# A change to a kernel

A Trainium2 kernel in raw Bass. Each change is traced through the code before it is run; then its result is given, and at the end why.

## The inputs

From the reference program:

~~~python
kernel_name = 'mk_prb_d1_jaxref_r8_8197c9'
_drawn_inputs = setup_inputs
def setup_inputs(seed: int=0):
    np.random.seed(seed)
    _w = jnp.asarray
    def _L0_attn_setup():
        import jax, jax.numpy as jnp
        import numpy as np
        D_MODEL = 256
        H = 16
        D_K = D_MODEL // H
        key = jax.random.key(seed)
        ks = jax.random.split(key, 9)
        b, n, d = (2, 256, D_MODEL)
        s = 1.0 / np.sqrt(d)
        return {'x': jax.random.normal(ks[0], (b, n, d), jnp.float32), 'Wq': jax.random.normal(ks[1], (d, d), jnp.float32) * s, 'bq': jax.random.normal(ks[2], (d,), jnp.float32) * 0.01, 'Wk': jax.random.normal(ks[3], (d, d), jnp.float32) * s, 'bk': jax.random.normal(ks[4], (d,), jnp.float32) * 0.01, 'Wv': jax.random.normal(ks[5], (d, d), jnp.float32) * s, 'bv': jax.random.normal(ks[6], (d,), jnp.float32) * 0.01, 'Wo': jax.random.normal(ks[7], (d, d), jnp.float32) * s, 'bo': jax.random.normal(ks[8], (d,), jnp.float32) * 0.01}
    _L0_attn_in = _L0_attn_setup()
    def _L0_ffn_setup():
        import jax, jax.numpy as jnp
        import numpy as np
        H = 256
        E = 16
        K = 4
        I = 176
        IS = 176 * 2
        B, S = (1, 128)
        key = jax.random.key(seed)
        ks = jax.random.split(key, 9)
        scale = 0.02
        return {'hidden_states': jax.random.normal(ks[0], (B, S, H), dtype=jnp.float32), 'gate_w': jax.random.normal(ks[1], (E, H), dtype=jnp.float32) * scale, 'w_gate': jax.random.normal(ks[2], (E, H, I), dtype=jnp.float32) * scale, 'w_up': jax.random.normal(ks[3], (E, H, I), dtype=jnp.float32) * scale, 'w_down': jax.random.normal(ks[4], (E, I, H), dtype=jnp.float32) * scale, 'sw_gate': jax.random.normal(ks[5], (H, IS), dtype=jnp.float32) * scale, 'sw_up': jax.random.normal(ks[6], (H, IS), dtype=jnp.float32) * scale, 'sw_down': jax.random.normal(ks[7], (IS, H), dtype=jnp.float32) * scale}
    _L0_ffn_in = _L0_ffn_setup()
    _d = {'L0_attn_x': _L0_attn_in['x'], 'L0_attn_Wq': _L0_attn_in['Wq'], 'L0_attn_bq': _L0_attn_in['bq'], 'L0_attn_Wk': _L0_attn_in['Wk'], 'L0_attn_bk': _L0_attn_in['bk'], 'L0_attn_Wv': _L0_attn_in['Wv'], 'L0_attn_bv': _L0_attn_in['bv'], 'L0_attn_Wo': _L0_attn_in['Wo'], 'L0_attn_bo': _L0_attn_in['bo'], 'L0_ffn_gate_w': _L0_ffn_in['gate_w'], 'L0_ffn_w_gate': _L0_ffn_in['w_gate'], 'L0_ffn_w_up': _L0_ffn_in['w_up'], 'L0_ffn_w_down': _L0_ffn_in['w_down'], 'L0_ffn_sw_gate': _L0_ffn_in['sw_gate'], 'L0_ffn_sw_up': _L0_ffn_in['sw_up'], 'L0_ffn_sw_down': _L0_ffn_in['sw_down']}
    _x0 = _d['L0_attn_x']
    _d['L0_attn_x'] = jax.random.normal(jax.random.fold_in(jax.random.key(seed), 1), (4, 1024, 256), dtype=_x0.dtype)
    del _x0
    return _d
def setup_inputs(seed=0):
    import zlib
    import numpy as np
    out = dict(_drawn_inputs(seed))
    spreads = {}
    factors = {'L0_attn_bq': 64.0,
     'L0_attn_bk': 64.0,
     'L0_attn_bv': 36.409,
     'L0_attn_bo': 39.848,
     'L0_ffn_gate_w': 8.0,
     'L0_ffn_w_gate': 8.0,
     'L0_ffn_w_up': 8.0,
     'L0_ffn_w_down': 7.998,
     'L0_ffn_sw_gate': 2.907,
     'L0_ffn_sw_up': 2.878,
     'L0_ffn_sw_down': 2.875,
     'L0_attn_Wq': 3.5,
     'L0_attn_Wk': 3.512,
     'L0_attn_Wv': 2.761}
    for name, (base, spread) in spreads.items():
        noise = np.random.default_rng([zlib.crc32(name.encode()), seed]).standard_normal(out[name].shape)
        drawn = base * np.exp(spread * noise) if base else spread * noise
        out[name] = jnp.asarray(drawn.astype(out[name].dtype))
    for name, factor in factors.items():
        out[name] = (out[name] * factor).astype(out[name].dtype)
    return out
~~~

## The kernel

This version passes the check below. Parts that the changes do not touch are left out, as marked.

~~~python
from contextlib import ExitStack
import concourse.bass as bass
from concourse import mybir
F32 = mybir.dt.float32
F16 = mybir.dt.float16
BF16 = mybir.dt.bfloat16
I32 = mybir.dt.int32
U32 = mybir.dt.uint32
ALU = mybir.AluOpType
ACT = mybir.ActivationFunctionType
AX = mybir.AxisListType
P = 128
XS = 64.0
WS = 256.0
HS = 8.0
PASSES = [(0, 0), (0, 1), (1, 0)]
Q_TERMS = [0, 0, 0, 1, 1, 2]
K_TERMS = [0, 1, 2, 0, 1, 0]
MASKED = -1e30
LN_EPS = 1e-5
def token_mixer_with_experts(nc, x, wq, bq, wk, bk, wv, bv, wo, bo,
                             gate_w, w_gate, w_up, w_down, sw_gate, sw_up, sw_down, out):
    B, N, D = x.shape
    T = B * N
    E, _, I = w_gate.shape
    SH = sw_gate.shape[1] // I
    EW = E + SH
    H, DK = 16, D // 16
    TOPK = 4
    HC = D // P
    IP = I // 2
    TT = T // P
    CH = 512
    NCH = T // CH
    TPC = CH // P
    HG = H // 4
    NG = B * HG
    KT = N // P
    QC = N // CH
    UT = T * TOPK // P + E
    RS = UT * P
    STK = len(Q_TERMS) * DK
    STM = STK + 3
# ... lines 44 to 46 left out
    xrow_d = nc.dram_tensor("xrow_d", (T + P, 2 * D), F16).ap()
    xcol_d = nc.dram_tensor("xcol_d", (TT, P, 4 * P), F16).ap()
    q_d = nc.dram_tensor("q_d", (3, D, T), BF16).ap()
    k_d = nc.dram_tensor("k_d", (3, D, T), BF16).ap()
    v_d = nc.dram_tensor("v_d", (T, H, 2 * DK), F32).ap()
    slot_d = nc.dram_tensor("slot_d", (RS, 2), I32).ap()
    rsum_d = nc.dram_tensor("rsum_d", (2, 4, N), F32).ap()
    keep = ExitStack()
    with keep:
        def alloc(ctx):
            def sb(name, shape, dt=F32):
                return ctx.enter_context(nc.sbuf_tensor(name, shape, dt))
            def ps(name, shape, dt=F32):
                return ctx.enter_context(nc.psum_tensor(name, shape, dt))
            def sem(name):
                return ctx.enter_context(nc.semaphore(name))
            return sb, ps, sem
# ... lines 64 to 81 left out
        s.maskq, s.maskk, s.logits, s.entry, s.slot_i, s.tile_e, s.B, s.N = maskq, maskk, logits, entry, slot_i, tile_e, B, N
        s.D, s.T, s.E, s.I, s.SH, s.EW, s.H, s.DK = D, T, E, I, SH, EW, H, DK
        s.TOPK, s.HC, s.IP, s.TT, s.CH, s.NCH, s.TPC, s.HG = TOPK, HC, IP, TT, CH, NCH, TPC, HG
# ... lines 85 to 89 left out
class Kernel:
    pass
def wait_apart(eng, sem, value, passed):
    eng.wait_ge(sem, value)
    eng.sem_inc(passed, 1)
def weights_and_constants(nc, s):
    D, E, EW, I, IP, HC, HG, DK = s.D, s.E, s.EW, s.I, s.IP, s.HC, s.HG, s.DK
    with ExitStack() as ctx:
        sb, ps, sem = s.alloc(ctx)
        NB = 3
# ... lines 100 to 109 left out
        def sources(e):
            if e < E:
                g, u, d = s.w_gate[e], s.w_up[e], s.w_down[e]
            else:
                c = slice((e - E) * I, (e - E + 1) * I)
                g, u, d = s.sw_gate[:, c], s.sw_up[:, c], s.sw_down[c, :]
            return (g.rearrange("(c p) i -> p c i", p=P), u.rearrange("(c p) i -> p c i", p=P),
                    d.rearrange("(c p) n -> p c n", p=IP))
# ... lines 118 to 150 left out
        def _(act):
            for e in range(EW):
                n = e % NB
                act.wait_ge(gu_in[n], 48 * (e // NB + 1))
                act.activation(s.gu_w[:, e, 0].rearrange("p c (a i) -> p c a i", a=2), gu[:, n], ACT.Copy,
                               scale=WS).then_inc(hi_made, 1)
                act.activation(s.dn_w[:, e, 0], dn[:, n], ACT.Copy, scale=WS).then_inc(hi_made, 1)
# ... lines 158 to 168 left out
def normalise_and_project(nc, s):
    D, E, HC, H, DK, TT, TPC, CH, NCH = s.D, s.E, s.HC, s.H, s.DK, s.TT, s.TPC, s.CH, s.NCH
    MO = D // P
    with ExitStack() as ctx:
# ... lines 173 to 180 left out
        X = sb("X", [P, 2, TPC, D])
        XN = sb("XN", [P, 2, TPC, D])
        XR = sb("XR", [P, 2, TPC, 2, D], F16)
        XT = sb("XT", [P, 2, TPC, 2, HC, P], F16)
# ... lines 185 to 191 left out
        F = sb("F", [P, 4, CH])
        R1 = sb("R1", [P, 4, CH])
        F3 = sb("F3", [P, 4, 3, CH], BF16)
        V = sb("V", [P, TPC, H, 2 * DK])
# ... lines 196 to 206 left out
        turned = sem("turned"); xt_done = sem("xt_done")
# ... lines 208 to 211 left out
        block = ctx.enter_context(nc.Block())
        def load_x(eng, p, src):
            eng.dma_start(X[:, p], src.rearrange("(j p) d -> p j d", p=P)).then_inc(x_in[p], 16)
        @block.sync
        def _(sp):
# ... lines 217 to 256 left out
        def _(act):
# ... lines 258 to 263 left out
            with act.Fori(0, NCH // 2) as cc:
                for p in range(2):
# ... lines 266 to 273 left out
                    for j in range(TPC):
                        if j % 2 == 0:
                            act.wait_ge(turned, TPC * c + j + 2)
                        if j == 0:
                            act.wait_ge(xt_st, cc * 32)
# ... lines 279 to 296 left out
        def _(dve):
            def newton(c, i, ins):
                ins.then_inc(nw_done, 1)
                dve.wait_ge(nw_done, 4 * c + i + 1)
# ... lines 301 to 311 left out
            with dve.Fori(0, NCH // 2) as cc:
                for p in range(2):
# ... lines 314 to 320 left out
                    dve.wait_ge(aggr, TPC * (c + 1))
                    dve.tensor_scalar(re_[:, :], mv[:, :, 1], LN_EPS, None, ALU.add).then_inc(ve_done, 1)
                    dve.wait_ge(ve_done, c + 1)
                    dve.reciprocal(rv[:, :], re_[:, :]).then_inc(rv_done, 1)
# ... lines 325 to 350 left out
        def _(pe):
# ... lines 352 to 356 left out
            with pe.Fori(0, NCH // 2) as cc:
                for p in range(2):
                    c = cc * 2 + p
                    for j in range(TPC):
# ... lines 361 to 363 left out
                        for a in range(2):
                            for h in range(HC):
                                o = (a * HC + h) * P
                                last = pe.transpose(tp[j // 2][:, j % 2, o:o + P],
                                                    XR[:, p, j, a, h * P:(h + 1) * P], s.ident16[:, :])
                        last.then_inc(turned, 1)
                    pe.wait_ge(xt_done, TPC * (c + 1))
                    pe.wait_ge(lg_out, c)
# ... lines 372 to 377 left out
                    for i in range(4):
                        w, m = i // MO, i % MO
                        pe.wait_ge(f_done, 4 * c if i < 2 else 4 * c + i - 1)
                        n = 0
                        for a, b in PASSES:
# ... lines 383 to 397 left out
def route(nc, s):
    TT, E, TOPK, UT, RS = s.TT, s.E, s.TOPK, s.UT, s.RS
# ... lines 400 to 444 left out
        def per_token(t):
            return t[:, :].rearrange("p (t a) -> p t a", a=1).broadcast_to([P, TT, E])
# ... lines 447 to 466 left out
        def _(act):
            act.wait_ge(step, 2)
            act.activation(ex[:, :, :], sh[:, :, :], ACT.Exp).then_inc(expd, 1)
        @block.tensor
        def _(pe):
            pe.wait_ge(const, 1)
            pe.wait_ge(mm, 1)
            pe.matmul(rank_p[:, :, :], tri[:, :], chosen[:, :, :], start=True, stop=True).then_inc(mm, 1)
            pe.matmul(cnt_p[:, :, :], ones[:, :], chosen[:, :, :], start=True, stop=True).then_inc(mm, 1)
# ... lines 476 to 478 left out
            def then(ins):
                done[0] += 1
                ins.then_inc(step, 1)
                dve.wait_ge(step, done[0])
# ... lines 483 to 541 left out
def attention_and_experts(nc, s):
    D, N, B, H, DK, HG, NG, KT, QC, CH, TT = s.D, s.N, s.B, s.H, s.DK, s.HG, s.NG, s.KT, s.QC, s.CH, s.TT
    STK, STM = s.STK, s.STM
    E, SH, I, IP, HC, UT, TOPK, T = s.E, s.SH, s.I, s.IP, s.HC, s.UT, s.TOPK, s.T
    with ExitStack() as ctx:
# ... lines 547 to 550 left out
        PB = 3
# ... lines 552 to 554 left out
        nm = sb("nm", [4 * KT, 2, 3, P], BF16)
        nres = sb("nres", [4 * KT, P])
        oe = sb("oe", [P, QC, CH])
        sums = sb("sums", [P, 4 * N // P])
        recs = sb("recs", [P, 4 * N // P])
        rb = sb("rb", [P, QC, CH])
        OT = sb("OT", [P, HG, N])
        YA = sb("YA", [P, 2, D])
        slots = sb("slots", [P, UT, 2], I32)
        GB, AHEAD = 4, 2
        idx = sb("idx", [P, GB], I32)
        XG = sb("XG", [P, GB, 2, HC, P], F16)
        XC = sb("XC", [P, 2, 2, HC, P], F16)
        xs = sb("xs", [P, 2, D])
        nothing = sb("nothing", [P, D])
        th = sb("th", [P, I])
        sg = sb("sg", [P, I])
        hf = sb("hf", [P, I])
        h16 = sb("h16", [IP, 2, 2, 2, P], F16)
        Y = sb("Y", [P, 2, D])
# ... lines 575 to 585 left out
        PIECES = 38
        SU = TT * SH
        NV = SU + UT
        B0U = SU // HG
        BU = UT // (NG - HG)
        def max_pieces():
            out = []
            for t in range(KT):
                for k0 in range(0, (t + 1) * P, CH):
                    w = min(CH, (t + 1) * P - k0)
                    n = CH // w if w in (128, 256, 512) else 1
                    for h in range(0, 4, n):
                        out.append((t, k0, w, h, n))
            assert len(out) == PIECES
            return out
        def key_steps():
            return [(q, t, max(0, t * P - q * CH)) for q in range(QC) for t in range((q + 1) * CH // P)]
        def score_pieces():
            out = []
            for n, (q, t, q0) in enumerate(key_steps()):
                w = CH - q0
                m = CH // w if w in (128, 256, 512) else 1
                for h in range(0, 4, m):
                    out.append((n, h, m))
            assert len(out) == PIECES
            return out
        MAXP, STEPS, SCP = max_pieces(), key_steps(), score_pieces()
        NST = len(STEPS)
        MAX_FROM, MAX_TO = 3, 33
        TURN = 35
        RECIPS, FINISH, OUT0 = 4, 10, 12
        RT = HG * BU
        ADDS = RT + KT
        def next_pieces(n):
            a = (n - MAX_FROM) * PIECES // (MAX_TO - MAX_FROM)
            z = (n - MAX_FROM + 1) * PIECES // (MAX_TO - MAX_FROM)
            return range(max(0, min(a, PIECES)), max(0, min(z, PIECES)))
        def units_at(n, many):
            return [j for j in range(many) if j * (PIECES - 2) // many == n]
        def tiles_at(n):
            return [t for t in range(KT) if 14 + 3 * t == n]
        def added_before(b, k):
            return 1 + (b - 1) * ADDS + k + max(0, min(KT, k - 5))
        qk_in = [sem("qk_in0"), sem("qk_in1")]
        v_in = [sem("v_in0"), sem("v_in1")]
# ... lines 631 to 636 left out
        scattered = sem("scattered"); sl_in = sem("sl_in"); idx_done = sem("idx_done"); pool_passed = sem("pool_passed")
        xg_in = [sem(f"xg_in{i}") for i in range(GB)]; sp_passed = sem("sp_passed")
        xc_in = [sem("xc_in0"), sem("xc_in1")]; xs_in = [sem("xs_in0"), sem("xs_in1")]
        xp_done = sem("xp_done"); xc_done = sem("xc_done"); gu_done = sem("gu_done"); th_done = sem("th_done")
        sg_done = sem("sg_done"); hf_done = sem("hf_done"); hT_done = sem("hT_done"); hh_done = sem("hh_done"); hl_done = sem("hl_done")
        y_done = sem("y_done"); yo_done = sem("yo_done"); out_st = [sem("out_st0"), sem("out_st1")]; added = sem("added")
        block = ctx.enter_context(nc.Block())
        def over_batches(eng, batch):
            batch(0, True, False)
            with eng.Fori(1, B - 1) as b:
                batch(b, False, False)
            batch(B - 1, False, True)
        @block.gpsimd
        def _(pool):
            for b in range(2):
                pool.memset(part[:, b, 1], -3.0e38)
            pool.memset(nothing[:, :], 0.0).then_inc(a_const, 1)
            pool.wait_ge(a_const, 1)
            pool.dma_start(s.out[T:T + P, :], nothing[:, :]).then_inc(added, 16)
            for i in range(TT * TOPK):
                pool.indirect_dma_start(s.slot_d, bass.IndirectOffsetOnAxis(ap=s.slot_i[:, i:i + 1], axis=0),
                                        s.entry[:, i, :], None).then_inc(scattered, 16)
            pool.wait_ge(scattered, 16 * TT * TOPK)
            pool.dma_start(slots[:, :, :].rearrange("p u a -> p (u a)"),
                           s.slot_d.rearrange("(p u) a -> p (u a)", p=P)).then_inc(sl_in, 16)
            pool.wait_ge(sl_in, 16)
            def gather(r, q):
                at = slots[:, r, 0:1] if isinstance(r, int) else \
                    slots[:, bass.ds(r, 1), 0:1].rearrange("p o a -> p (o a)")
                pool.tensor_copy(idx[:, q:q + 1], at).then_inc(idx_done, 1)
                wait_apart(pool, idx_done, r + 1, pool_passed)
                pool.indirect_dma_start(XG[:, q].rearrange("p a c t -> p (a c t)"), None, s.xrow_d,
                                        bass.IndirectOffsetOnAxis(ap=idx[:, q:q + 1], axis=0)).then_inc(xg_in[q], 16)
            def scatter_add(b, k, r):
                wait_apart(pool, yo_done, r + TT + 1, pool_passed)
                wait_apart(pool, added, 16 * added_before(b, k), pool_passed)
                pool.indirect_dma_start(s.out, bass.IndirectOffsetOnAxis(ap=idx[:, k % GB:k % GB + 1], axis=0),
                                        Y[:, k % 2], None, compute_op=ALU.add).then_inc(added, 16)
            def add_attention(tile, t, adds):
                wait_apart(pool, ya_done, tile + 2, pool_passed)
                wait_apart(pool, added, 16 * adds, pool_passed)
                pool.dma_start(s.out[bass.ds(tile * P, P), :], YA[:, t % 2], accum_op=ALU.add).then_inc(added, 16)
            for r in range(AHEAD):
                gather(r, r % GB)
            for i in range(2):
                pool.wait_ge(out_st[i], 16 * TT // 2)
            def batch(b, last):
                for k in range(RT):
                    r = (b - 1) * RT + k
                    if not last or k + AHEAD < RT:
                        gather(r + AHEAD, (k + AHEAD) % GB)
                    scatter_add(b, k, r)
                    t = k - 5
                    if 0 <= t < KT:
                        add_attention((b - 1) * KT + t, t, added_before(b, k) + 1)
            with pool.Fori(1, B - 1) as b:
                batch(b, False)
            batch(B - 1, True)
            for t in range(KT):
                tile = (B - 1) * KT + t
                add_attention(tile, t, 1 + UT + tile)
            pool.wait_ge(added, 16 * (1 + UT + TT))
        @block.sync
        def _(sp):
            def load_group(b, hg, p):
                t0 = b * N
                for dst, src, terms in ((Ks, s.k_d, K_TERMS), (Qs, s.q_d, Q_TERMS)):
                    for n, a in enumerate(terms):
                        sp.dma_start(dst[n * DK:(n + 1) * DK, p],
                                     src[a, hg * 4 * DK:(hg + 1) * 4 * DK, bass.ds(t0, N)]
                                     .rearrange("(h r) t -> r h t", h=4)).then_inc(qk_in[p], 16)
                sp.dma_start(Vs[:, p].rearrange("p k h e -> p k (h e)"),
                             s.v_d[bass.ds(t0, N), 4 * hg:4 * hg + 4, :]
                             .rearrange("(k p) h e -> p k (h e)", p=P)).then_inc(v_in[p], 16)
            def send_max(g, p):
                sp.wait_ge(nm_done, g + 1)
                for a in range(3):
                    sp.dma_start(Qs[STK + a:STK + a + 1, p].rearrange("o h (t q) -> o (h t) q", q=P),
                                 nm[:, p, a, :]).then_inc(nm_in, 16)
            def send_sums(g, q2):
                sp.wait_ge(oe_done, QC * (g + 1))
                for h in range(4):
                    sp.dma_start(sums[32 * h:32 * h + 32, :],
                                 oe[32 * h + DK:32 * h + DK + 1].rearrange("o q (p c) -> o (q p) c", p=32 // QC))\
                        .then_inc(sums_in, 16)
                sp.wait_ge(rec_done, g + 1)
                sp.dma_start(s.rsum_d[q2].rearrange("h (p c) -> (h p) c", p=32), recs[:, :]).then_inc(rec_st, 16)
                wait_apart(sp, rec_st, 16 * (g + 1), sp_passed)
                for h in range(4):
                    sp.dma_start(rb[32 * h:32 * h + 32].rearrange("p q c -> p (q c)"),
                                 s.rsum_d[q2, h:h + 1, :].broadcast_to([32, N])).then_inc(rb_in, 16)
            def shared_tile(t):
                if t >= 2:
                    sp.wait_ge(gu_done, SH * (t - 1))
                sp.dma_start(XC[:, t % 2].rearrange("p a c t -> p (a c t)"), s.xcol_d[t]).then_inc(xc_in[t % 2], 16)
                if t >= 2:
                    sp.wait_ge(yo_done, t - 1)
                sp.dma_start(xs[:, t % 2], s.xf[t * P:(t + 1) * P, :]).then_inc(xs_in[t % 2], 16)
            def store_shared(t):
                sp.wait_ge(yo_done, t + 1)
                sp.dma_start(s.out[t * P:(t + 1) * P, :], Y[:, t % 2]).then_inc(out_st[t % 2], 16)
            def batch(b, first, last):
                for hg in range(HG):
                    g = b * HG + hg
                    p = hg % 2
                    if not (last and hg == HG - 1):
                        sp.wait_ge(pv_done, NST * g)
                        load_group(b if hg < HG - 1 else b + 1, (hg + 1) % HG, 1 - p)
                    if not (first and hg == 0):
                        send_sums(g - 1, 1 - p)
                    if first:
                        for j in range(B0U // SH):
                            t = hg * (B0U // SH) + j
                            store_shared(t)
                            if t + 2 < TT:
                                shared_tile(t + 2)
                    if not (last and hg == HG - 1):
                        send_max(g + 1, 1 - p)
            load_group(0, 0, 0)
            shared_tile(0)
            shared_tile(1)
            send_max(0, 0)
            over_batches(sp, batch)
            send_sums(NG - 1, 1)
            for i in range(2):
                sp.wait_ge(out_st[i], 16 * TT // 2)
        @block.tensor
        def _(pe):
            def max_piece(g, p, r, n):
                t, k0, w, h0, nh = MAXP[n]
                bank = smp[n % 2]
                if n == 0:
                    pe.wait_ge(qk_in[p], 16 * 12 * (r + 1))
                if not (isinstance(g, int) and PIECES * g + n < 2):
                    pe.wait_ge(red_done, PIECES * g + n - 1)
                for i in range(nh):
                    h = h0 + i
                    diag = k0 + w == (t + 1) * P
                    last = pe.matmul(bank[:, i * w:(i + 1) * w], Qs[0:STK, p, h, t * P:(t + 1) * P],
                                     Ks[0:STK, p, h, k0:k0 + w], start=True, stop=not diag)
                    if diag:
                        last = pe.matmul(bank[:, (i + 1) * w - P:(i + 1) * w], s.identb[:, :], s.maskq[:, :],
                                         start=False, stop=True)
                last.then_inc(smax_done, 1)
            def turn_max(g, p, turned, units):
                pe.wait_ge(rmax_done, g + 1)
                if turned is not None:
                    pe.wait_ge(xc_done, turned + 1)
                if units is not None:
                    pe.wait_ge(hl_done, units)
                pe.transpose(mxp, rmax[:, p, :], s.ident[:, :]).then_inc(mT_done, 1)
            def score_piece(g, p, n):
                st, h0, nh = SCP[n]
                q, t, q0 = STEPS[st]
                w = CH - q0
                bank = stp[n % 2]
                if n == 0:
                    pe.wait_ge(nm_in, 48 * (g + 1))
                if not (isinstance(g, int) and PIECES * g + n < 2):
                    pe.wait_ge(exp_done, PIECES * g + n - 1)
                for i in range(nh):
                    h = h0 + i
                    diag = t * P >= q * CH
                    last = pe.matmul(bank[:, i * w:(i + 1) * w], Ks[:, p, h, t * P:(t + 1) * P],
                                     Qs[:, p, h, q * CH + q0:(q + 1) * CH], start=True, stop=not diag)
                    if diag:
                        last = pe.matmul(bank[:, i * w:i * w + P], s.identb[:, :], s.maskk[:, :],
                                         start=False, stop=True)
                last.then_inc(st_done, 1)
            def values(g, p, r, st):
                q, t, q0 = STEPS[st]
                w = CH - q0
                if st == 0:
                    pe.wait_ge(v_in[p], 16 * (r + 1))
                if t == 0 and not (isinstance(g, int) and g + q == 0):
                    pe.wait_ge(oe_done, QC * g + q)
                lastp = max(n for n, x in enumerate(SCP) if x[0] == st)
                pe.wait_ge(exp_done, PIECES * g + lastp + 1)
                for h in range(4):
                    last = pe.matmul(pvp[32 * h:32 * h + 32, q0:CH], Vs[:, p, t, h, :],
                                     probs[:, st % PB, h * w:(h + 1) * w], start=t == 0,
                                     stop=t == (q + 1) * CH // P - 1, tile_position=(0, 32 * h))
                last.then_inc(pv_done, 1)
            def project(tile, t, normal, youts):
                if t == 0:
                    pe.wait_ge(ot_done, normal)
                pe.wait_ge(ya_done, tile + 1)
                pe.wait_ge(yo_done, youts)
                for hg in range(HG):
                    last = pe.matmul(wop, OT[:, hg, t * P:(t + 1) * P], s.woP[:, hg, :],
                                     start=hg == 0, stop=hg == HG - 1)
                last.then_inc(wo_done, 1)
            def turn_rows(b, k, maxima, units):
                r = (b - 1) * RT + k
                q = k % GB
                pe.wait_ge(xg_in[q], 16 * ((b - 1) * (RT // GB) + k // GB + 1))
                pe.wait_ge(xc_done, r + 1)
                pe.wait_ge(nm_done, maxima)
                pe.wait_ge(hl_done, units)
                for a in range(2):
                    for h in range(HC):
                        o = (a * HC + h) * P
                        last = pe.transpose(xp[:, o:o + P], XG[:, q, a, h], s.ident16[:, :])
                last.then_inc(xp_done, 1)
            def expert_of(r):
                at = s.tile_e[0:1, r:r + 1] if isinstance(r, int) else s.tile_e[0:1, bass.ds(r, 1)]
                return pe.value_load(at, min_val=0, max_val=E - 1)
            def weights_of(t, e, *ix):
                if isinstance(e, int):
                    return t[(slice(None), e) + ix]
                return t[(slice(None), bass.ds(e, 1)) + ix].rearrange("p o i -> p (o i)")
            def gate_up(v, xb, e):
                if not (isinstance(v, int) and v == 0):
                    pe.wait_ge(hf_done, v)
                n = 0
                for a, b in PASSES:
                    for h in range(HC):
                        last = pe.matmul(gup[:, 0:2 * I], XC[:, xb, a, h], weights_of(s.gu_w, e, b, h, slice(0, 2 * I)),
                                         start=n == 0, stop=n == 5)
                        n += 1
                last.then_inc(gu_done, 1)
            def turn_h(v, turned, maxima):
                pe.wait_ge(hf_done, v + 1)
                if turned is not None:
                    pe.wait_ge(xc_done, turned + 1)
                pe.wait_ge(nm_done, maxima)
                for c in range(2):
                    last = pe.transpose(hp[:, c * P:(c + 1) * P], hf[:, c * IP:(c + 1) * IP], s.ident[:, :])
                last.then_inc(hT_done, 1)
            def down(v, hb, e, begin, end):
                pe.wait_ge(hl_done, v + 1)
                n = 0
                for c in range(2):
                    for a, b in PASSES:
                        last = pe.matmul(yp, h16[:, hb, a, c], weights_of(s.dn_w, e, b, c, slice(0, D)),
                                         start=begin and n == 0, stop=end and n == 5)
                        n += 1
                last.then_inc(y_done, 1)
            def shared_down(v):
                if v >= SH and v % SH == 0:
                    pe.wait_ge(yo_done, v // SH)
                down(v, v % 2, E + v % SH, v % SH == 0, v % SH == SH - 1)
            def routed_down(b, k, e, projected):
                r = (b - 1) * RT + k
                pe.wait_ge(yo_done, TT + r)
                pe.wait_ge(ya_done, (b - 1) * KT + projected + 1)
                down(SU + r, k % 2, e, True, True)
            def batch(b, first, last):
                projected = 0
                turned = 0
                downs = 0
                units = 0
                many = B0U if first else BU
                e_before = None
                if not first:
                    r0 = (b - 1) * RT
                    turn_rows(b, 0, b * HG + 1, SU + r0)
                    turned = 1
                for hg in range(HG):
                    g = b * HG + hg
                    p = hg % 2
                    more = not (last and hg == HG - 1)
                    r = b * (HG // 2) + hg // 2
                    nst = 0
                    for n in range(PIECES):
                        here = units_at(n, B0U if first else BU)
                        for j in here:
                            if first:
                                v = hg * B0U + j
                                if v % SH == 0:
                                    pe.wait_ge(xc_in[v // SH % 2], 16 * (v // SH // 2 + 1))
                                gate_up(v, v // SH % 2, E + v % SH)
                                if v:
                                    shared_down(v - 1)
                            else:
                                k = hg * BU + j
                                e = expert_of(r0 + k)
                                pe.wait_ge(xc_done, r0 + k + 2)
                                gate_up(SU + r0 + k, k % 2, e)
                                if k:
                                    routed_down(b, k - 1, e_before, projected)
                                    downs += 1
                                e_before = e
                        score_piece(g, p, n)
                        maxima = g + 2 if more and n > TURN else g + 1
                        for j in units_at(n - 1, many):
                            if first:
                                turn_h(hg * B0U + j, None, maxima)
                            else:
                                turn_h(SU + r0 + hg * BU + j, r0 + turned, maxima)
                            units = hg * many + j + 1
                        if more:
                            for m in next_pieces(n):
                                max_piece(g + 1, 1 - p, b * (HG // 2) + (hg + 1) // 2, m)
                            if n == TURN:
                                turn_max(g + 1, 1 - p, None if first else r0 + turned,
                                         units if first else SU + r0 + units)
                        if not first and hg == 0:
                            for t in tiles_at(n):
                                project((b - 1) * KT + t, t, QC * g, TT + r0 + downs)
                                projected += 1
                        while nst < NST and SCP[n][0] > nst:
                            values(g, p, r, nst)
                            nst += 1
                        if not first:
                            for j in here:
                                k = hg * BU + j
                                if k + 1 < RT:
                                    turn_rows(b, k + 1, g + 2 if more and n >= TURN else g + 1, SU + r0 + units)
                                    turned += 1
                    while nst < NST:
                        values(g, p, r, nst)
                        nst += 1
                if first:
                    shared_down(SU - 1)
                else:
                    routed_down(b, RT - 1, e_before, projected)
            pe.wait_ge(a_ones, 1)
            for n in range(PIECES):
                max_piece(0, 0, 0, n)
            turn_max(0, 0, None, None)
            over_batches(pe, batch)
            for t in range(KT):
                project((B - 1) * KT + t, t, QC * NG, TT + UT)
        @block.vector
        def _(dve):
            def reduce_piece(g, p, n):
                t, k0, w, h0, nh = MAXP[n]
                dve.wait_ge(smax_done, PIECES * g + n + 1)
                dve.tensor_reduce(part[:, p, k0 // CH, h0:h0 + nh, t],
                                  smp[n % 2][:, 0:nh * w].rearrange("p (h k) -> p h k", h=nh), AX.X,
                                  ALU.max).then_inc(red_done, 1)
            def close_max(g, p):
                dve.wait_ge(red_done, PIECES * (g + 1))
                dve.tensor_tensor(rmax[:, p, :], part[:, p, 0].rearrange("p h t -> p (h t)"),
                                  part[:, p, 1].rearrange("p h t -> p (h t)"), ALU.max).then_inc(rmax_done, 1)
                dve.wait_ge(mT_done, g + 1)
                dve.tensor_scalar(nm[:, p, 0], mxp, -1.0, None, ALU.mult).then_inc(nm_a, 1)
                dve.wait_ge(nm_a, 3 * g + 1)
                dve.scalar_tensor_tensor(out=nres[:, :], in0=mxp, scalar=-1.0, in1=nm[:, p, 0], op0=ALU.mult,
                                         op1=ALU.subtract).then_inc(nm_a, 1)
                dve.wait_ge(nm_a, 3 * g + 2)
                dve.tensor_copy(nm[:, p, 1], nres[:, :]).then_inc(nm_a, 1)
                dve.wait_ge(nm_a, 3 * g + 3)
                dve.tensor_tensor(nm[:, p, 2], nres[:, :], nm[:, p, 1], ALU.subtract).then_inc(nm_done, 1)
            def out_chunk(g, q):
                dve.wait_ge(pv_done, NST * g + (CH // P if q == 0 else NST))
                dve.tensor_copy(oe[:, q], pvp[:, :]).then_inc(oe_done, 1)
            def reciprocals(g):
                dve.wait_ge(sums_in, 64 * (g + 1))
                dve.reciprocal(recs[:, :], sums[:, :]).then_inc(rec_done, 1)
            def normalise(g, hg):
                dve.wait_ge(rb_in, 64 * (g + 1))
                for q in range(QC):
                    dve.tensor_tensor(OT[:, hg, q * CH:(q + 1) * CH], rb[:, q], oe[:, q], ALU.mult).then_inc(ot_done, 1)
            def silu_times_up(v):
                dve.wait_ge(th_done, v + 1)
                dve.scalar_tensor_tensor(out=sg[:, :], in0=th[:, :], scalar=1.0, in1=gup[:, 0:I],
                                         op0=ALU.add, op1=ALU.mult).then_inc(sg_done, 1)
                dve.wait_ge(sg_done, v + 1)
                if not (isinstance(v, int) and v == 0):
                    dve.wait_ge(hT_done, v)
                dve.scalar_tensor_tensor(out=hf[:, :], in0=sg[:, :], scalar=0.5 * HS / (XS * WS) ** 2,
                                         in1=gup[:, I:2 * I], op0=ALU.mult, op1=ALU.mult).then_inc(hf_done, 1)
            def low_part(v, hb):
                dve.wait_ge(hh_done, v + 1)
                dve.tensor_tensor(h16[:, hb, 1].rearrange("i c t -> i (c t)"), hp,
                                  h16[:, hb, 0].rearrange("i c t -> i (c t)"), ALU.subtract).then_inc(hl_done, 1)
            def shared_out(t):
                dve.wait_ge(y_done, SH * (t + 1))
                dve.wait_ge(xs_in[t % 2], 16 * (t // 2 + 1))
                if t >= 2:
                    dve.wait_ge(out_st[t % 2], 16 * (t // 2))
                dve.scalar_tensor_tensor(out=Y[:, t % 2], in0=yp, scalar=1.0 / (HS * WS), in1=xs[:, t % 2],
                                         op0=ALU.mult, op1=ALU.add).then_inc(yo_done, 1)
            def attention_out(tile, t, adds):
                dve.wait_ge(wo_done, tile + 1)
                dve.wait_ge(added, 16 * adds)
                dve.tensor_copy(YA[:, t % 2], wop).then_inc(ya_done, 1)
            def batch(b, first, last):
                many = B0U if first else BU
                for hg in range(HG):
                    g = b * HG + hg
                    p = hg % 2
                    more = not (last and hg == HG - 1)
                    for n in range(PIECES):
                        here = units_at(n, B0U if first else BU)
                        for j in here:
                            v = hg * B0U + j if first else SU + (b - 1) * RT + hg * BU + j
                            if first and v % SH == 0 and v:
                                shared_out(v // SH - 1)
                            silu_times_up(v)
                        if more:
                            for m in next_pieces(n):
                                reduce_piece(g + 1, 1 - p, m)
                        for j in units_at(n - 1, many):
                            low_part(hg * B0U + j if first else SU + (b - 1) * RT + hg * BU + j, j % 2)
                        if more:
                            if n == TURN:
                                close_max(g + 1, 1 - p)
                        if not first and hg == 0:
                            for t in tiles_at(n):
                                attention_out((b - 1) * KT + t, t,
                                              added_before(b, 0) if t < 2 else added_before(b, t + 3) + 2)
                        if not (first and hg == 0):
                            if n == RECIPS:
                                reciprocals(g - 1)
                            if n == FINISH:
                                normalise(g - 1, (hg - 1) % HG)
                        if n == OUT0:
                            out_chunk(g, 0)
                    out_chunk(g, 1)
                if first:
                    shared_out(TT - 1)
            dve.sem_inc(ya_done, 1)
            dve.memset(Ks[STK:STM], 1.0).then_inc(a_ones, 1)
            dve.wait_ge(a_const, 1)
            for n in range(PIECES):
                reduce_piece(0, 0, n)
            close_max(0, 0)
            over_batches(dve, batch)
            reciprocals(NG - 1)
            normalise(NG - 1, HG - 1)
            for t in range(KT):
                attention_out((B - 1) * KT + t, t, 1 + UT + (B - 1) * KT + max(0, t - 1))
        @block.scalar
        def _(act):
            def exps(g, n):
                st, h0, nh = SCP[n]
                w = CH - STEPS[st][2]
                act.wait_ge(st_done, PIECES * g + n + 1)
                if h0 == 0 and not (isinstance(g, int) and NST * g + st < PB):
                    act.wait_ge(pv_done, NST * g + st - PB + 1)
                act.activation(probs[:, st % PB, h0 * w:(h0 + nh) * w], stp[n % 2][:, 0:nh * w], ACT.Exp,
                               scale=float(DK) ** -0.5).then_inc(exp_done, 1)
            def gates(v):
                act.wait_ge(gu_done, v + 1)
                if not (isinstance(v, int) and v == 0):
                    act.wait_ge(sg_done, v)
                act.activation(th[:, :], gup[:, 0:I], ACT.Tanh, scale=0.5 / (XS * WS)).then_inc(th_done, 1)
            def high_part(v, hb):
                act.wait_ge(hT_done, v + 1)
                if not (isinstance(v, int) and v < 2):
                    act.wait_ge(y_done, v - 1)
                act.activation(h16[:, hb, 0].rearrange("i c t -> i (c t)"), hp, ACT.Copy).then_inc(hh_done, 1)
            def columns(r, q):
                act.wait_ge(xp_done, r + 1)
                act.wait_ge(gu_done, SU + r - 1)
                act.activation(XC[:, q].rearrange("p a c t -> p (a c t)"), xp, ACT.Copy).then_inc(xc_done, 1)
            def routed_out(b, k):
                r = (b - 1) * RT + k
                act.wait_ge(y_done, SU + r + 1)
                if k == 0:
                    act.wait_ge(sl_in, 16)
                    for i in range(2):
                        act.wait_ge(out_st[i], 16 * TT // 2)
                act.wait_ge(added, 16 * (added_before(b, 0) if k < 2 else added_before(b, k - 2) + 1))
                weight = slots[:, :, :].bitcast(F32)[:, bass.ds(r, 1), 1:2].rearrange("p o a -> p (o a)")
                act.activation(Y[:, k % 2], yp, ACT.Copy, scale=weight).then_inc(yo_done, 1)
            def batch(b, first, last):
                r0 = None if first else (b - 1) * RT
                if not first:
                    columns(r0, 0)
                for hg in range(HG):
                    g = b * HG + hg
                    for n in range(PIECES):
                        here = units_at(n, B0U if first else BU)
                        for j in here:
                            v = hg * B0U + j if first else SU + r0 + hg * BU + j
                            gates(v)
                            if not first and hg * BU + j:
                                routed_out(b, hg * BU + j - 1)
                        exps(g, n)
                        for j in units_at(n - 1, B0U if first else BU):
                            high_part(hg * B0U + j if first else SU + r0 + hg * BU + j, j % 2)
                        for j in here:
                            k = hg * BU + j
                            if not first and k + 1 < RT:
                                columns(r0 + k + 1, (k + 1) % 2)
                if not first:
                    routed_out(b, RT - 1)
            act.sem_inc(xc_done, 1)
            over_batches(act, batch)
_INS = ["L0_attn_x", "L0_attn_Wq", "L0_attn_bq", "L0_attn_Wk", "L0_attn_bk", "L0_attn_Wv", "L0_attn_bv",
        "L0_attn_Wo", "L0_attn_bo", "L0_ffn_gate_w", "L0_ffn_w_gate", "L0_ffn_w_up", "L0_ffn_w_down",
        "L0_ffn_sw_gate", "L0_ffn_sw_up", "L0_ffn_sw_down"]
def kernel(**inputs):
    import numpy as _np
    import concourse.bacc as _bacc
    from concourse import mybir as _mybir
    from concourse.bass_utils import run_bass_kernel_spmd as _run
    nc = _bacc.Bacc("TRN2", target_bir_lowering=False, num_devices=1)
    arrays, args = {}, []
    for name in _INS:
        a = _np.ascontiguousarray(inputs[name])
        arrays[name] = a
        args.append(nc.dram_tensor(name, a.shape, _mybir.dt.from_np(a.dtype), kind="ExternalInput").ap())
    b, n, d = inputs["L0_attn_x"].shape
    args.append(nc.dram_tensor("out_0", (b * n + P, d), _mybir.dt.from_np(_np.dtype("float32")),
# ... lines 1136 to 1140 left out
~~~

## The check

Each version is built for the chip and then run in the instruction-level simulator with its race detector on. The run must end, and the outputs must be finite and agree with the reference within bounds. A version can fail by a data race, a semaphore race, a deadlock, NaN or inf, wrong values, a read of memory that it has not written, or a refusal by the build. The simulator fills memory that was never written with NaN and refuses most reads of bytes that still belong to an earlier tile. The race detector takes semaphore waits and drains, with what follows from them, as order. Queue order serves between TensorE's matmuls and transposes, except in the row-tile case below; on another engine it does not order a compute instruction's write after an earlier compute instruction's read, whatever the distance. It also counts as data races, when nothing orders them, two engines on one PSUM bank and 32-partition quadrant, reads included; two matmuls from different row tiles of one tiling mode into one bank and quadrant; and two Pool instructions in which different Q7 cores both read or both write the same 16 partitions, the cores being counted from each operand's start partition. A wait on an engine's compute instruction covers its earlier compute instructions. Most reads of SBUF or PSUM bytes last written under another tensor's name are refused, padding included.

## Change 1, to the kernel above

~~~diff
--- before.py
+++ after.py
@@ -611,8 +611,8 @@
             return out
         MAXP, STEPS, SCP = max_pieces(), key_steps(), score_pieces()
         NST = len(STEPS)
-        MAX_FROM, MAX_TO = 3, 33
-        TURN = 35
+        MAX_FROM, MAX_TO = 4, 30
+        TURN = 31
         RECIPS, FINISH, OUT0 = 4, 10, 12
         RT = HG * BU
         ADDS = RT + KT
@@ -643,7 +643,7 @@
         block = ctx.enter_context(nc.Block())
         def over_batches(eng, batch):
             batch(0, True, False)
-            with eng.Fori(1, B - 1) as b:
+            for b in range(1, B - 1):
                 batch(b, False, False)
             batch(B - 1, False, True)
         @block.gpsimd
@@ -689,7 +689,7 @@
                     t = k - 5
                     if 0 <= t < KT:
                         add_attention((b - 1) * KT + t, t, added_before(b, k) + 1)
-            with pool.Fori(1, B - 1) as b:
+            for b in range(1, B - 1):
                 batch(b, False)
             batch(B - 1, True)
             for t in range(KT):
@@ -725,16 +725,24 @@
                 for h in range(4):
                     sp.dma_start(rb[32 * h:32 * h + 32].rearrange("p q c -> p (q c)"),
                                  s.rsum_d[q2, h:h + 1, :].broadcast_to([32, N])).then_inc(rb_in, 16)
-            def shared_tile(t):
+            def shared_columns(t):
                 if t >= 2:
                     sp.wait_ge(gu_done, SH * (t - 1))
                 sp.dma_start(XC[:, t % 2].rearrange("p a c t -> p (a c t)"), s.xcol_d[t]).then_inc(xc_in[t % 2], 16)
+            def shared_rows(t):
                 if t >= 2:
                     sp.wait_ge(yo_done, t - 1)
                 sp.dma_start(xs[:, t % 2], s.xf[t * P:(t + 1) * P, :]).then_inc(xs_in[t % 2], 16)
             def store_shared(t):
                 sp.wait_ge(yo_done, t + 1)
                 sp.dma_start(s.out[t * P:(t + 1) * P, :], Y[:, t % 2]).then_inc(out_st[t % 2], 16)
+            def shared_tiles(begin, end):
+                for t in range(max(0, begin), end):
+                    if t + 2 < TT:
+                        shared_columns(t + 2)
+                    store_shared(t)
+                    if t + 2 < TT:
+                        shared_rows(t + 2)
             def batch(b, first, last):
                 for hg in range(HG):
                     g = b * HG + hg
@@ -745,16 +753,15 @@
                     if not (first and hg == 0):
                         send_sums(g - 1, 1 - p)
                     if first:
-                        for j in range(B0U // SH):
-                            t = hg * (B0U // SH) + j
-                            store_shared(t)
-                            if t + 2 < TT:
-                                shared_tile(t + 2)
+                        shared_tiles(hg * (B0U // SH) - 1, (hg + 1) * (B0U // SH) - 1)
                     if not (last and hg == HG - 1):
                         send_max(g + 1, 1 - p)
+                if first:
+                    shared_tiles(TT - 1, TT)
             load_group(0, 0, 0)
-            shared_tile(0)
-            shared_tile(1)
+            for t in range(2):
+                shared_columns(t)
+                shared_rows(t)
             send_max(0, 0)
             over_batches(sp, batch)
             send_sums(NG - 1, 1)
~~~

### Trace

1. The diff, hunk by hunk.
 - Constants: `MAX_FROM, MAX_TO` go 3, 33 to 4, 30 and `TURN` goes 35 to 31. These place `max_piece`/`reduce_piece` (`smp` banks, `part`), `turn_max` (`mxp`) and `close_max` (`nm`, `nm_done`).
 - `over_batches`: the `Fori` becomes a Python range, so `b` is an int for 1 and 2 on sync, tensor, vector and scalar.
 - Pool: the same unrolling.
 - Sync: `shared_tile` splits into `shared_columns` (`XC`, `xc_in`) and `shared_rows` (`xs`, `xs_in`). New `shared_tiles` orders columns, store, rows.
 - Sync `batch`: the eight tiles per head group shift down by one, and tile `TT - 1` moves after the loop.
 - Sync prologue: tiles 0 and 1 are loaded through the two new functions.

2. Sizes: B=4, N=1024, T=4096, TT=32, HG=4, NG=16, KT=8, SH=2, UT=128+16=144, SU=64, B0U=16, BU=144/12=12, RT=48, PIECES=38.

3. Does the new spread still cover all 38 maximum pieces? At n=4 the range is 0 to 38//26=1. At n=16 it is 12*38//26=17 to 13*38//26=19. At n=29 it is 25*38//26=36 to 38. At n=3 both ends clamp to 0, and at n=30 both clamp to 38. Every piece is issued by n=29, before `TURN`=31. `close_max` waits `red_done, PIECES * (g + 1)`, which is then complete.

4. Can `turn_max` at n=31 wait for something later?
 - First batch: `units_at` gives n = 0,2,4,6,9,11,13,15,18,20,22,24,27,29,31,33 for j=0..15. `turn_h` for j=13 is at n=30, so `units` is hg*16+14. Vector runs that `low_part` at n=30.
 - Later batches: j sits at n=3j. `turn_h` for j=10 is at n=31 ahead of `turn_max`, and Vector's `low_part` for j=10 precedes `close_max` at n=31. `turned` is hg*12+12, and Scalar's `columns` for it is at n=30.
 - After the turn, `turn_h` at n=32 (first batch) uses `n > TURN`, so it waits `nm_done` g+2. `turn_rows` at n=33 uses `n >= TURN`, also g+2. Both follow a `close_max` that only needs `mT_done` from n=31.
 The move of `TURN` is consistent.

5. Unrolling: do the int branches change meaning? `isinstance(g, int) and PIECES * g + n < 2` is false for g=4 to 11, so the wait stays. `NST * g + st < PB` is likewise false there. `gather` takes `slots[:, r, 0:1]` with int r, which is in range: the highest r+AHEAD from batches 1 and 2 is 97. `tile_e[0:1, r:r + 1]` is in range too, and `e` still comes from `value_load`. `added_before(b, k)` is the same arithmetic. Register allocation over the longer unrolled stream cannot be settled from the printed lines, and nothing there shows a fault.

6. Are the split loads themselves ordered? `shared_columns(t + 2)` waits `gu_done` SH*(t+1)=2t+2, so both `gate_up` reads of tile t in that `XC` half are finished. `shared_rows(t + 2)` waits `yo_done` t+1, so `shared_out(t)` has read that `xs` half. `store_shared(t)` still precedes the rows load, and `shared_out` still waits on `out_st`. No overwrite arises here.

7. Which tiles does sync load, and when? hg=0 calls `shared_tiles(-1, 7)`: t=0..6, loading columns 2..8. hg=1 calls `shared_tiles(7, 15)`: t=7..14, loading 9..16. hg=2 runs t=15..22, hg=3 runs t=23..30, and the call after the loop stores t=31. All 32 tiles are stored once. The old hg=0 ran t=0..7 and therefore loaded tile 9 before leaving the group; now tile 9's columns belong to hg=1.

8. Does hg=0 itself finish? For t=6, columns(8) needs `gu_done` 14 and the store needs `yo_done` 7. `shared_out(6)` runs on Vector at v=14, that is j=14, n=31. Then `send_max(1, 1)` waits `nm_done` 2, from `close_max` at n=31. Sync gets through and starts hg=1.

9. What precedes columns(9) on sync in hg=1? First `sp.wait_ge(pv_done, NST * g)` and `load_group`, which Tensor satisfies at the end of group 0. Then `send_sums(0, 0)`: `oe_done` 2 comes from `out_chunk(0, 1)`, then the sums are copied, then `sp.wait_ge(rec_done, g + 1)` waits for 1. Only afterwards comes `shared_tiles(7, 15)`, whose first action is columns(9). Question: can Vector issue `reciprocals(0)` without tile 9?

10. Vector raises `rec_done` in `reciprocals(g - 1)` at hg=1, `n == RECIPS`, n=4. In that same n=4, the `for j in here` loop runs earlier. `units_at(4, 16)` contains j=2, since 2*36//16=4, so v=16+2=18. As 18 % 2 == 0, Vector first calls `shared_out(8)`, which waits `y_done` SH*9=18, and then `silu_times_up(18)`, which waits `th_done` 19.

11. Tensor's side at hg=1, n=4, v=18: v//SH=9, so it executes `pe.wait_ge(xc_in[v // SH % 2], 16 * (v // SH // 2 + 1))`, namely `xc_in[1]` >= 80. Tiles 1, 3, 5 and 7 have brought it to 64; only columns(9) gives 80. `gate_up(18)` and then `shared_down(17)`, the 18th `y_done`, come after this wait. So `y_done` stays at 17. `th_done` 19 also needs Scalar's `gates(18)`, which waits `gu_done` 19 from that `gate_up`.

12. Could anything else break the cycle? `xc_in` is incremented only in `shared_columns`, on sync's stream. `rec_done` is incremented only in `reciprocals`. Sync executes its stream in order and is held at `rec_done` 1; Vector is held at `y_done` 18; Tensor is held at `xc_in[1]` 80. The Trainium skill's page "Trainium Architecture — The Big Picture" says each engine has its own instruction stream and they synchronise only through semaphores, so no other path advances one of them. The earlier v=16 and v=17 use tile 8, which is present, so the stop is reached exactly at n=4. The old order had tile 9 loaded before `send_sums(0)`, so `gate_up(18)` ran and `reciprocals(0)` followed.

13. Weighing. The constants, the unrolling and the buffer reuse in the split loads showed no fault in the printed lines; lines left out of `kernel` and the setup functions are not judged. The cycle sync to Vector to Tensor to sync in batch 0, hg=1, n=4 does not depend on timing, because it lies in program order and unique increments. The forecast is a deadlock, met on every schedule before any output is complete.

Verdict before the run: it deadlocks (chance of passing: 3 in 100).

### Result

The version deadlocked.

~~~text
DeadlockException: Deadlock detected!
simulate(): machine quiescent with 5 timeline(s) still parked — deadlock:
  Core 0: SP waits for DVE, DVE waits for PE, PE waits for SP.
  The program has branches, so an instruction said to be still to come may never run.
  Core 0: SP is stuck at I-4756 (DMACopy, kernel.py:723): rec_done (Sem170) is 0 and must be >= 1. DVE I-30258 (Reciprocal, kernel.py:994) would add 1, but comes 6 instructions after I-30248, where DVE is stuck; 15 more instructions would add to it.
  Core 0: DVE is stuck at I-30248 (EventSemaphore, just before kernel.py:1017): y_done (Sem198) is 17 and must be >= 18. PE I-6123 (Matmult, kernel.py:878) would add 1, but comes 12 instructions after I-6110, where PE is stuck; 190 more instructions would add to it.
  Core 0: PE is stuck at I-6110 (EventSemaphore, just before kernel.py:861): xc_in1 (Sem186) is 64 and must be >= 80. SP I-4764 (DMACopy, kernel.py:731) would add 16, but comes 6 instructions after I-4756, where SP is stuck; 11 more instructions would add to it.
  Core 0: PL is stuck at I-2631 (EventSemaphore, just before kernel.py:666): out_st0 (Sem200) is 64 and must be >= 256. SP I-4772 (DMACopy, kernel.py:738) would add 16, but comes 10 instructions after I-4756, where SP is stuck; 11 more instructions would add to it.
  Core 0: ACT is stuck at I-33315 (EventSemaphore, just before kernel.py:1083): gu_done (Sem191) is 18 and must be >= 19. PE I-6116 (Matmult, kernel.py:861) would add 1, but comes 6 instructions after I-6110, where PE is stuck; 189 more instructions would add to it.
~~~

## Trying a fix

Steps 9 to 12 found this: SP, at `rec_done` 0, has `shared_columns(9)` still ahead; PE needs it at `xc_in1` 64 of 80, and DVE waits at `y_done` 17 of 18. Each group's first shifted column load must precede the next `send_sums`; tiles 17 and 25 repeat the slip.

~~~diff
--- before.py
+++ after.py
@@ -739,5 +739,5 @@
             def shared_tiles(begin, end):
                 for t in range(max(0, begin), end):
-                    if t + 2 < TT:
+                    if begin < t and t + 2 < TT:
                         shared_columns(t + 2)
                     store_shared(t)
@@ -757,4 +757,6 @@
                     if not (last and hg == HG - 1):
                         send_max(g + 1, 1 - p)
+                    if first and hg < HG - 1:
+                        shared_columns((hg + 1) * (B0U // SH) + 1)
                 if first:
                     shared_tiles(TT - 1, TT)
~~~

Columns 9, 17 and 25 now follow `send_max` in groups 0 to 2; their `gu_done` waits for 16, 32 and 48 are met by the same group's last `gate_up`. The `begin < t` test skips exactly those loads later, so each tile loads once. Row loads and stores keep their shift: `shared_out(8)` needs rows 8 and store 6, both already issued. The remaining risk is a fault in the moved turn or the unrolling that the deadlock hid. Chance of passing: 87 in 100.

The patched version passed the check.

The run confirms the cure: every wait of the patched version is met, though it was not run on a chip. The patch takes the column loads of tiles 9, 17 and 25 back to the group before, after `send_max`; the store and row shifts stay. The `gu_done` waits hold back nothing needed: the next group's `pv_done` comes later on PE. The moved `TURN` and the unrolling passed together with it. No other place needs mending.

## Why change 1 failed

Rule, from the code: an engine issuing in order cannot reach an increment placed behind a wait that depends on it. Before the change, `shared_tile(9)`, which held the column load, stood in group 0, ahead of the next `send_sums`, and this protected the lines. A chip would hang too: the cycle consists only of semaphore waits in instruction order, and the Trainium skill's page "Debugging Trainium Hangs" names unsatisfiable waits as a cause (not run on a chip).

The trace in hindsight. The forecast was right, and by the real cause; steps 7 and 9 to 12 decided it, and their values hold on a recount. The message bears out the `units_at` arithmetic of step 10. Step 5 left register allocation open, and the build and the later pass showed no fault there. Step 4's move of `TURN` was exercised only in group 0 before the stop; the patched version ran it through every batch and passed. Left-out lines carried no weight.

To carry over. When a change moves loads or other increments later on one queue, list the waits that now precede each moved one, and check whether any other engine's increment for those waits sits behind work needing that load or increment.
